# A change to a kernel

A Trainium2 kernel in raw Bass. Each change is traced through the code before it is run; then its result is given, and at the end why.

## The inputs

From the reference program:

~~~python
kernel_name = 'mk_dlrm_tower_d1_rec_r8_32f0d0'
~~~

The reference program's inputs, by name, type and shape:

~~~text
dense_ctx: float32 [512, 16]
ids: int32 [512, 26]
tbl_0: float32 [1250, 32]
tbl_1: float32 [1250, 32]
tbl_2: float32 [1000, 32]
tbl_3: float32 [1000, 32]
tbl_4: float32 [1000, 32]
tbl_5: float32 [12500, 32]
tbl_6: float32 [12500, 32]
tbl_7: float32 [1250, 32]
tbl_8: float32 [12500, 32]
tbl_9: float32 [1000, 32]
tbl_10: float32 [1000, 32]
tbl_11: float32 [125000, 32]
tbl_12: float32 [125000, 32]
tbl_13: float32 [1250, 32]
tbl_14: float32 [12500, 32]
tbl_15: float32 [12500, 32]
tbl_16: float32 [12500, 32]
tbl_17: float32 [1000, 32]
tbl_18: float32 [125000, 32]
tbl_19: float32 [125000, 32]
tbl_20: float32 [125000, 32]
tbl_21: float32 [12500, 32]
tbl_22: float32 [12500, 32]
tbl_23: float32 [1000, 32]
tbl_24: float32 [125000, 32]
tbl_25: float32 [12500, 32]
W_top1: float32 [272, 512]
b_top1: float32 [512]
W_top2: float32 [512, 256]
b_top2: float32 [256]
W_top3: float32 [256, 1]
L0_rec_W1: float32 [128, 26, 26]
L0_rec_b1: float32 [128]
L0_rec_W2: float32 [128, 128, 26]
L0_rec_b2: float32 [128]
~~~

## The kernel

This version passes the check below.

~~~python
from contextlib import ExitStack
import concourse.bass as bass
from concourse import mybir
F32 = mybir.dt.float32
I32 = mybir.dt.int32
ALU = mybir.AluOpType
ACT = mybir.ActivationFunctionType
P = 128
QUARTERS = 4
ROWS = P // QUARTERS
def tri(j):
    return j * (j + 1) // 2
def dlrm_tower(nc, dense, ids, tables, W_top1, b_top1, W_top2, b_top2, W_top3, W1, b1, W2, b2, out):
    BATCH, ND = dense.shape
    NF = ids.shape[1]
    K = tables[0].shape[1]
    H = W1.shape[0]
    H1, H2 = W_top2.shape
    BLOCKS = BATCH // P
    assert H == P and K == P // QUARTERS and BATCH % P == 0 and H1 % P == 0 and H2 % P == 0
    M1, M2 = H1 // P, H2 // P
    HALF = NF // 2
    assert NF == 2 * HALF and tri(HALF) + 1 <= 96
    NP = tri(HALF)
    ALONE = 96
    ROWS_OF = [ALONE, ALONE + HALF]
    NCH = 2
    NL = NF + 1
    WIDE = NL * QUARTERS
    PER = 4
    GROUPS = ROWS // PER
    NG = NCH * GROUPS
    RING = 4
    assert PER * WIDE <= 512 and NG % RING == 0
    SHORT, SPLIT, MOVED, HOST = 7, 7, 8, 9
    assert tri(SHORT) <= 32 < tri(SPLIT + 1) <= 64 and tri(MOVED + 1) <= 64 and tri(HOST + 1) <= 64
    MOVES = 5
    N_OWN = HALF - HOST
    PER_CHUNK = N_OWN + HALF
    N_CROSS = (HALF - 1) // QUARTERS
    assert N_CROSS * QUARTERS == HALF - 1
    N_Z1 = NCH + N_CROSS
    N_SLOTS = N_Z1 + NCH * PER_CHUNK
    def own(c, l):
        return N_Z1 + c * PER_CHUNK + l - HOST
    def cross(c, m):
        return N_Z1 + c * PER_CHUNK + N_OWN + m
    STAY = [[(own(c, l), HALF * c + l, tri(l + 1)) for l in range(HOST + 1, HALF)] +
            [(cross(c, m), HALF * (1 - c) + m, NP + 1) for m in range(SPLIT + 2, HALF)] for c in range(NCH)]
    MOVE = [[(cross(c, m), HALF * (1 - c) + m, ALONE + tri(SHORT)) for m in range(SHORT)] +
            [(cross(c, SPLIT), HALF * (1 - c) + SPLIT, P),
             (cross(c, SPLIT + 1), HALF * (1 - c) + SPLIT + 1, ALONE + tri(SPLIT + 1) - 32),
             (own(c, HOST), HALF * c + HOST, 64 + tri(MOVED + 1))] for c in range(NCH)]
    FIRST, SECOND = 3, 9
    EARLY = 3
    JOIN_A = [(0, 0, 3), (0, 3, 6), (0, 6, 9), (0, 9, HALF), (1, 1, 5), (1, 5, 9), (1, 9, HALF)]
    LATE = 2
    SPREAD_TO = [HALF, 19, 23, NF]
    AHEAD = 6
    HIDE = 1
    PACK_AT = [8, 11]
    SPREAD_AT = [12, 13, 14, 15, 22, 23, 24, 25]
    PARTS = [0, HALF, NF]
    CUTS = [0, HALF, NF - 3, NF]
    NCUT = len(CUTS) - 1
    SAME = HALF * (HALF + 1)
    FW = SAME + HALF * HALF + 1
    with ExitStack() as ctx:
        def sb(name, shape, dt=F32):
            return ctx.enter_context(nc.sbuf_tensor(name, shape, dt))
        def bank(name):
            return ctx.enter_context(nc.psum_tensor(name, [P, 512], F32))
        def sem(name):
            return ctx.enter_context(nc.semaphore(name))
        idx = sb("idx", [P, BLOCKS + 1, NF], I32)
        idx_now = sb("idx_now", [P, NF], I32)
        emb = sb("emb", [P, NF, K])
        embT = sb("embT", [P, ROWS, NF])
        diag = sb("diag", [P, ROWS, NF + 1, QUARTERS])
        pairs = [sb(f"pairs{c}", [P, ROWS, ROWS_OF[c]]) for c in range(NCH)]
        room_t = sb("room_t", [P, NCH, NL, P])
        T = [room_t[:, c, :, :] for c in range(NCH)]
        w2t = room_t[:, :, :, :].rearrange("p c l h -> p (c l) h")[:, 0:NF, :]
        across = sb("across", [P, N_CROSS, P])
        w1_nat = sb("w1_nat", [P, NF, NF])
        w1f = sb("w1f", [P, FW])
        F = sb("F", [P, NF, FW])
        same = F[:, :, 0:SAME].rearrange("p c (r s) -> p c r s", s=HALF + 1)
        mixed = F[:, :, SAME:FW - 1].rearrange("p c (b a) -> p c b a", a=HALF)
        room_w = sb("room_w", [P, max(N_SLOTS * P, H * NF)])
        w2_nat = room_w[:, 0:H * NF].rearrange("p (i l) -> p i l", l=NF)
        w12 = room_w[:, 0:N_SLOTS * P].rearrange("p (s h) -> p s h", h=P)
        w12t = sb("w12t", [P, N_SLOTS, P])
        zero = sb("zero", [P, 1])
        one = sb("one", [P, 1])
        top1 = sb("top1", [P, 2, H1])
        top1d = sb("top1d", [ND + 1, H1])
        top2 = sb("top2", [P, M1, H2])
        top3 = sb("top3", [P, M2])
        b2_sb = sb("b2_sb", [P, 1])
        kb2 = sb("kb2", [P, 1])
        bt2 = sb("bt2", [P, M2])
        dense_nat = sb("dense_nat", [P, BLOCKS, ND + 1])
        denseT = sb("denseT", [ND + 1, BLOCKS, P])
        ident = sb("ident", [P, P])
        z = sb("z", [P, 2, P])
        h1 = sb("h1", [P, M1, P])
        h2 = sb("h2", [P, M2, P])
        y = sb("y", [1, P])
        ring = [bank(f"ring{n}") for n in range(RING)]
        z2_ps = bank("z2_ps")
        z1_ps = bank("z1_ps")
        h1_ps = [bank("h1_ps0"), bank("h1_ps1")]
        turn_ps = [h1_ps[0], h1_ps[1], z1_ps]
        assert M1 % 2 == 0 and M1 // 2 * P <= 512 and M2 == 2
        M1H = M1 // 2
        h2_at = [z2_ps[:, 0:P], z1_ps[:, 0:P]]
        y_ps = z2_ps[0:1, P:2 * P]
        s_ids = sem("s_ids")
        s_w1 = sem("s_w1")
        s_w2 = sem("s_w2")
        s_dense = sem("s_dense")
        s_top = sem("s_top")
        s_ident0 = sem("s_ident0")
        s_ident = sem("s_ident")
        s_idx = sem("s_idx")
        s_emb = [sem(f"s_emb{f}") for f in range(NF)]
        s_room = sem("s_room")
        s_set = sem("s_set")
        s_clear = sem("s_clear")
        s_w1f0 = sem("s_w1f0")
        s_w1f = sem("s_w1f")
        s_turned = sem("s_turned")
        s_pairs = sem("s_pairs")
        s_fold = sem("s_fold")
        s_packed = sem("s_packed")
        s_w12t = sem("s_w12t")
        s_kb2 = sem("s_kb2")
        s_diag_act = sem("s_diag_act")
        s_diag = sem("s_diag")
        s_dT_ps = sem("s_dT_ps")
        s_dT = sem("s_dT")
        s_w2t_ps = sem("s_w2t_ps")
        s_w2t = sem("s_w2t")
        s_F_ps = sem("s_F_ps")
        s_F = sem("s_F")
        s_w12_ps = sem("s_w12_ps")
        s_w12 = sem("s_w12")
        s_T_ps = sem("s_T_ps")
        s_T = sem("s_T")
        s_z2_ps = sem("s_z2_ps")
        s_z1_ps = sem("s_z1_ps")
        s_z2 = sem("s_z2")
        s_z1 = sem("s_z1")
        s_h1_ps = sem("s_h1_ps")
        s_h1 = sem("s_h1")
        s_h2_ps = sem("s_h2_ps")
        s_h2 = sem("s_h2")
        s_y_ps = sem("s_y_ps")
        s_y = sem("s_y")
        s_out = sem("s_out")
        GROUP_ENDS = [0, N_Z1 + N_OWN, N_Z1 + PER_CHUNK, N_SLOTS]
        W12_BATCHES = [[range(n, min(n + 4, end)) for n in range(first, end, 4)]
                       for first, end in zip(GROUP_ENDS, GROUP_ENDS[1:])]
        BATCH_0 = [0, len(W12_BATCHES[0]), len(W12_BATCHES[0]) + len(W12_BATCHES[1])]
        N_BATCHES = BATCH_0[-1] + len(W12_BATCHES[-1])
        assert BATCH_0[1] <= len(turn_ps)
        W12_BANK = [turn_ps[n % len(turn_ps)] for n in range(BATCH_0[2])] + \
                   [ring[n % RING] for n in range(N_BATCHES - BATCH_0[2])]
        AT = GROUPS + GROUPS // 2
        W2_BATCHES = [range(n, min(n + 4, NF)) for n in range(0, NF, 4)]
        NTOP = 7
        block = ctx.enter_context(nc.Block())
        def pack(engine, copy, b, c):
            own_l, cross_l = HALF * c, HALF * (1 - c)
            engine.wait_ge(s_T, NG * b + GROUPS * (c + 1))
            if c == 1:
                alone = T[1][ALONE:ALONE + HALF, HALF:NF, :]
                for q in range(QUARTERS):
                    copy(across[q * ROWS:q * ROWS + HALF, :, :],
                                          alone[:, q * N_CROSS:(q + 1) * N_CROSS, :])
                copy(T[0][ALONE:ALONE + HALF, NF, :], alone[:, HALF - 1, :]).then_inc(s_packed, 1)
            copy(T[c][ALONE:ALONE + tri(SHORT), cross_l:cross_l + SHORT, :],
                                  T[c][0:tri(SHORT), own_l:own_l + SHORT, :])
            copy(T[c][ALONE:P, cross_l + SPLIT, :], T[c][0:32, own_l + SPLIT, :])
            left = tri(SPLIT + 1) - 32
            copy(T[c][ALONE:ALONE + left, cross_l + SPLIT + 1, :],
                                  T[c][32:32 + left, own_l + SPLIT, :]).then_inc(s_packed, 1)
            if c == 1:
                engine.wait_ge(s_packed, MOVES * b + 3)
            copy(T[c][64:64 + tri(MOVED + 1), own_l + HOST, :],
                                  T[c][0:tri(MOVED + 1), own_l + MOVED, :]).then_inc(s_packed, 1)
        @block.sync
        def _(sp):
            sp.dma_start(idx[:, 0:BLOCKS, :], ids.rearrange("(q p) f -> p q f", p=P)).then_inc(s_ids, 16)
            sp.dma_start(room_w[0:P // 2, 0:H * NF], W2.rearrange("h i l -> h (i l)")[0:P // 2, :]).then_inc(s_w2, 16)
            sp.dma_start(w1_nat[:, :, :], W1).then_inc(s_w1, 16)
            sp.dma_start(w1f[:, FW - 1:FW], b1.rearrange("(p o) -> p o", o=1)).then_inc(s_w1, 16)
            sp.dma_start(dense_nat[:, :, 0:ND], dense.rearrange("(q p) d -> p q d", p=P)).then_inc(s_dense, 16)
            sp.wait_ge(s_F_ps, 1)
            sp.dma_start(top1[:, :, :], W_top1[0:2 * P, :].rearrange("(c p) n -> p c n", p=P)).then_inc(s_top, 16)
            sp.dma_start(top1d[0:ND, :], W_top1[2 * P:2 * P + ND, :]).then_inc(s_top, 16)
            sp.dma_start(top1d[ND:ND + 1, :], b_top1.rearrange("(o n) -> o n", o=1)).then_inc(s_top, 16)
            sp.dma_start(top2[:, :, :], W_top2.rearrange("(c p) n -> p c n", p=P)).then_inc(s_top, 16)
            sp.dma_start(b2_sb[:, :], b2.rearrange("(p o) -> p o", o=1)).then_inc(s_top, 16)
            with nc.allow_non_contiguous_dma(reason="a few hundred words"):
                sp.dma_start(bt2[:, :], b_top2.rearrange("(c p) -> p c", p=P)).then_inc(s_top, 16)
                sp.dma_start(top3[:, :], W_top3.rearrange("(c p) o -> p (c o)", p=P)).then_inc(s_top, 16)
            with nc.sync.Fori(0, BLOCKS) as b:
                sp.wait_ge(s_y, b + 1)
                sp.dma_start(out[bass.ds(b * P, P), :].rearrange("p o -> o p"), y[:, :]).then_inc(s_out, 16)
            sp.wait_ge(s_out, 16 * BLOCKS)
        @block.gpsimd
        def _(pool):
            nc.gpsimd.memset(ident[:, :], 0.0).then_inc(s_ident0, 1)
            pool.wait_ge(s_ident0, 1)
            nc.gpsimd.affine_select(out=ident[:, :], in_=ident[:, :], compare_op=ALU.not_equal, fill=1.0, base=0,
                                    pattern=[[-1, P]], channel_multiplier=1).then_inc(s_ident, 1)
            def gathers(b, later):
                for part in range(len(PARTS) - 1):
                    pool.wait_ge(s_idx, b * (len(PARTS) - 1) + part + 1)
                    if later:
                        pool.sem_inc(s_room, 1)
                    for f in range(PARTS[part], PARTS[part + 1]):
                        nc.gpsimd.indirect_dma_start(emb[:, f, :], None, tables[f],
                                                     bass.IndirectOffsetOnAxis(ap=idx_now[:, f:f + 1], axis=0)
                                                     ).then_inc(s_emb[f], 16)
            gathers(0, False)
            with nc.gpsimd.Fori(1, BLOCKS) as b:
                gathers(b, True)
        @block.scalar
        def _(act):
            act.dma_start(room_w[P // 2:P, 0:H * NF], W2.rearrange("h i l -> h (i l)")[P // 2:P, :]).then_inc(s_w2, 16)
            act.wait_ge(s_set, 1)
            nc.scalar.copy(diag[:, :, :, :].rearrange("p r l q -> p (r l q)"),
                           zero[:, 0:1].to_broadcast([P, ROWS * NL * QUARTERS])).then_inc(s_clear, 1)
            nc.scalar.copy(w12t[:, :, :].rearrange("p s n -> p (s n)"),
                           zero[:, 0:1].to_broadcast([P, N_SLOTS * P])).then_inc(s_clear, 1)
            act.wait_ge(s_clear, 1)
            for q in range(QUARTERS):
                last = nc.scalar.copy(diag[q * ROWS:(q + 1) * ROWS, :, NF, q],
                                      one[q * ROWS:(q + 1) * ROWS, 0:1].to_broadcast([ROWS, ROWS]))
            last.then_inc(s_clear, 1)
            act.wait_ge(s_dT_ps, 1)
            nc.scalar.copy(denseT[:, :, :].rearrange("p b (r q) -> p b q r", q=QUARTERS),
                           h1_ps[0][0:ND + 1, :].rearrange("p (b q r) -> p b q r", b=BLOCKS, q=QUARTERS)).then_inc(s_dT, 1)
            def keep_w2t(n):
                batch = W2_BATCHES[n]
                act.wait_ge(s_w2t_ps, n + 1)
                nc.scalar.copy(w2t[:, batch[0]:batch[-1] + 1, :], turn_ps[n % 2 + 1][:, 0:len(batch) * P].rearrange(
                    "p (l h) -> p l h", h=P)).then_inc(s_w2t, 1)
            def spread(b, part, quarters=range(QUARTERS)):
                f0, f1 = CUTS[part], CUTS[part + 1]
                for q in quarters:
                    quarter = slice(q * ROWS, (q + 1) * ROWS)
                    if q == 0:
                        act.wait_ge(s_turned, NF * b + f1)
                    last = nc.scalar.copy(diag[quarter, :, f0:f1, q], embT[quarter, :, f0:f1])
                    if q == QUARTERS - 1:
                        last.then_inc(s_diag_act, 1)
            keep_w2t(0)
            keep_w2t(1)
            for c in range(NF):
                act.wait_ge(s_F_ps, c + 1)
                nc.scalar.copy(F[:, c, :], ring[c % RING][:, 0:FW]).then_inc(s_F, 1)
                if c % 4 == 3 and c // 4 + 2 < len(W2_BATCHES):
                    keep_w2t(c // 4 + 2)
                if c in SPREAD_AT:
                    part, q = divmod(SPREAD_AT.index(c), QUARTERS)
                    spread(0, part, [q])
            for part in range(len(SPREAD_AT) // QUARTERS, NCUT):
                spread(0, part)
            def keep_T(b, first, end):
                for n in range(first, end):
                    c, g = divmod(n, GROUPS)
                    act.wait_ge(s_T_ps, NG * b + n + 1)
                    rows = ROWS_OF[c]
                    src = ring[n % RING][0:rows, 0:PER * WIDE].rearrange("p (r l q) -> p l r q", r=PER, q=QUARTERS)
                    dst = T[c][0:rows, :, g * PER * QUARTERS:(g + 1) * PER * QUARTERS].rearrange(
                        "p l (r q) -> p l r q", q=QUARTERS)
                    nc.scalar.copy(dst, src).then_inc(s_T, 1)
            def keep_z1(b):
                act.wait_ge(s_z1_ps, b + 1)
                nc.scalar.copy(z[:, 0, :], z1_ps[:, 0:P]).then_inc(s_z1, 1)
            def keep_z2(b):
                act.wait_ge(s_z2_ps, b + 1)
                nc.scalar.activation(z[:, 1, :], z2_ps[:, 0:P], ACT.Identity, bias=kb2[:, 0:1]).then_inc(s_z2, 1)
            def relu1(b):
                for half in range(2):
                    act.wait_ge(s_h1_ps, 2 * b + half + 1)
                    nc.scalar.activation(h1[:, half * M1H:(half + 1) * M1H, :], h1_ps[half][:, 0:M1H * P].rearrange(
                        "p (m n) -> p m n", n=P), ACT.Relu).then_inc(s_h1, 1)
            def relu2(b):
                for m in range(M2):
                    act.wait_ge(s_h2_ps, M2 * b + m + 1)
                    nc.scalar.activation(h2[:, m, :], h2_at[m], ACT.Relu,
                                         bias=bt2[:, m:m + 1]).then_inc(s_h2, 1)
            def keep_y(b, later=True):
                act.wait_ge(s_y_ps, b + 1)
                if later:
                    act.wait_ge(s_out, 16 * b)
                nc.scalar.copy(y[:, :].rearrange("p (q r) -> p r q", q=QUARTERS),
                               y_ps.rearrange("p (r q) -> p r q", q=QUARTERS)).then_inc(s_y, 1)
            def keep_w12(group):
                for n, slots in enumerate(W12_BATCHES[group], BATCH_0[group]):
                    act.wait_ge(s_w12_ps, n + 1)
                    nc.scalar.copy(w12[:, slots[0]:slots[-1] + 1, :], W12_BANK[n][:, 0:len(slots) * P].rearrange(
                        "p (s h) -> p s h", h=P)).then_inc(s_w12, 1)
            keep_w12(0)
            keep_T(0, 0, AT)
            keep_w12(1)
            keep_T(0, AT, NG)
            act.wait_ge(s_top, 16 * NTOP)
            nc.scalar.mul(kb2[:, :], b2_sb[:, :], float(K)).then_inc(s_kb2, 1)
            pack(act, nc.scalar.copy, 0, 0)
            pack(act, nc.scalar.copy, 0, 1)
            keep_w12(2)
            act.wait_ge(s_kb2, 1)
            spread(1, 0)
            keep_z1(0)
            for part in range(1, NCUT - 1):
                spread(1, part)
            keep_z2(0)
            spread(1, NCUT - 1)
            relu1(0)
            relu2(0)
            def block_after(b, later=True):
                keep_T(b, 0, HIDE)
                keep_y(b - 1, later)
                keep_T(b, HIDE, NG)
                keep_z1(b)
                keep_z2(b)
                relu1(b)
                relu2(b)
            block_after(1, False)
            with nc.scalar.Fori(2, BLOCKS) as b:
                block_after(b)
            keep_y(BLOCKS - 1)
        @block.vector
        def _(dve):
            nc.vector.memset(zero[:, :], 0.0)
            nc.vector.memset(one[:, :], 1.0).then_inc(s_set, 1)
            nc.vector.memset(dense_nat[:, :, ND:ND + 1], 1.0)
            nc.vector.memset(idx[:, BLOCKS, :], 0)
            nc.vector.memset(across[:, :, :], 0.0)
            for c in range(NCH):
                nc.vector.memset(pairs[c][:, :, NP:NP + 1], 1.0)
                last = nc.vector.memset(pairs[c][:, :, NP + 1:ALONE], 0.0)
            last.then_inc(s_set, 1)
            dve.wait_ge(s_ids, 16)
            for part in range(len(PARTS) - 1):
                fields = slice(PARTS[part], PARTS[part + 1])
                nc.vector.tensor_copy(idx_now[:, fields], idx[:, 0, fields]).then_inc(s_idx, 1)
            def turn(b, f):
                dve.wait_ge(s_emb[f], 16 * (b + 1))
                nc.vector.transpose(embT[:, :, f], emb[:, f, :]).then_inc(s_turned, 1)
                if f + 1 in PARTS:
                    fields = slice(PARTS[PARTS.index(f + 1) - 1], f + 1)
                    ids_next = idx[:, bass.ds(b + 1, 1), fields].rearrange("p o f -> p (o f)")
                    nc.vector.tensor_copy(idx_now[:, fields], ids_next).then_inc(s_idx, 1)
            def multiply(b, f):
                c, j = divmod(f, HALF)
                f0 = HALF * c
                dve.wait_ge(s_turned, NF * b + f + 1)
                last = nc.vector.tensor_tensor(pairs[c][:, :, tri(j):tri(j + 1)], embT[:, :, f0:f + 1],
                                               embT[:, :, f:f + 1].to_broadcast([P, ROWS, j + 1]), ALU.mult)
                if j == HALF - 1:
                    last.then_inc(s_pairs, 1)
            def add_alone():
                nc.vector.tensor_copy(pairs[1][:, :, ALONE:ALONE + HALF], embT[:, :, 0:HALF])
            def spread(b, f0, f1):
                for q in range(QUARTERS):
                    quarter = slice(q * ROWS, (q + 1) * ROWS)
                    last = nc.vector.tensor_copy(diag[quarter, :, f0:f1, q], embT[quarter, :, f0:f1])
                if f1 == NF:
                    last.then_inc(s_diag, 1)
            def spread(b, f0, f1):
                dve.wait_ge(s_turned, NF * b + f1)
                for q in range(QUARTERS):
                    quarter = slice(q * ROWS, (q + 1) * ROWS)
                    last = nc.vector.tensor_copy(diag[quarter, :, f0:f1, q], embT[quarter, :, f0:f1])
                if f1 == NF:
                    last.then_inc(s_diag, 1)
            def products(b, c, first=0, end=HALF):
                for j in range(first, end + (end == HALF)):
                    f = HALF * c + j
                    if j < HALF:
                        turn(b, f)
                    if j == 0 and c == 1:
                        add_alone()
                    elif j > 0:
                        multiply(b, f - 1)
            def start_block(b):
                dve.wait_ge(s_pairs, NCH * b)
            def start_pairs(b, c):
                dve.wait_ge(s_T_ps, NG * b - NG + GROUPS * (c + 1))
            def work_on(b):
                start_block(b)
                for f in range(NF + 1):
                    if f < NF:
                        turn(b, f)
                    if f == 0:
                        start_pairs(b, 0)
                    elif f == HALF:
                        multiply(b, f - 1)
                        start_pairs(b, 1)
                        add_alone()
                    else:
                        multiply(b, f - 1)
                    if f in PACK_AT:
                        pack(dve, nc.vector.tensor_copy, b - 1, PACK_AT.index(f))
                    if f + 1 in SPREAD_TO:
                        n = SPREAD_TO.index(f + 1)
                        if n == 0:
                            dve.wait_ge(s_T_ps, NG * b)
                        spread(b, SPREAD_TO[n - 1] if n else 0, f + 1)
            def own_rows(c, l0, l1, j, n):
                at = tri(j)
                if l1 <= SHORT:
                    return [(w12t[:, cross(c, l0):cross(c, l1), ALONE + at:ALONE + at + n], 0, n)]
                if l0 == SPLIT:
                    low = max(0, min(n, 32 - at))
                    return [(w12t[:, cross(c, l0 + k):cross(c, l0 + k) + 1, ALONE + at + i0 - 32 * k:ALONE + at + i1 - 32 * k],
                             i0, i1) for k, i0, i1 in ((0, 0, low), (1, low, n)) if i0 < i1]
                if l0 == MOVED:
                    return [(w12t[:, own(c, HOST):own(c, HOST) + 1, 64 + at:64 + at + n], 0, n)]
                return [(w12t[:, own(c, l0):own(c, l1), at:at + n], 0, n)]
            def ranges(l0):
                ends = ((0, SHORT), (SPLIT, MOVED), (MOVED, HOST), (HOST, HALF))
                return [(max(a, l0), b) for a, b in ends if max(a, l0) < b]
            def F_own(c, w, a, b):
                w = slice(HALF * c + w.start, HALF * c + w.stop) if isinstance(w, slice) else HALF * c + w
                if c == 0:
                    return same[:, w, a, b]
                return same[:, w, b, slice(a.start + 1, a.stop + 1) if isinstance(a, slice) else a + 1]
            def join_own(c, step, first=0, end=HALF):
                swap = "p i l -> p l i"
                for j in range(first, end):
                    if step == 0:
                        for l0, l1 in [r for r in ranges(j) if r[0] == j]:
                            for rows, i0, i1 in own_rows(c, j, j + 1, j, j + 1):
                                last = nc.vector.tensor_copy(rows[:, 0, :], F_own(c, j, j, slice(i0, i1)))
                        for l0, l1 in ranges(j + 1):
                            for rows, i0, i1 in own_rows(c, l0, l1, j, j + 1):
                                second = F_own(c, j, slice(l0, l1), slice(i0, i1))
                                last = nc.vector.tensor_tensor(rows, F_own(c, slice(l0, l1), j, slice(i0, i1)),
                                                               second if c == 0 else second.rearrange(swap), ALU.add)
                    elif j > 0:
                        for l0, l1 in ranges(j):
                            for rows, i0, i1 in own_rows(c, l0, l1, j, j):
                                third = F_own(c, slice(i0, i1), slice(l0, l1), j)
                                last = nc.vector.tensor_tensor(rows, rows, third.rearrange(swap), ALU.add)
                return last
            def join_cross(c, step):
                swap = "p i l -> p l i"
                for j in range(HALF):
                    rows = w12t[:, cross(c, 0):cross(c, HALF), tri(j):tri(j) + j + 1]
                    if step == 0 and c == 0:
                        last = nc.vector.tensor_tensor(rows, same[:, HALF:NF, j, 0:j + 1], mixed[:, j, :, 0:j + 1], ALU.add)
                    elif step == 0:
                        last = nc.vector.tensor_tensor(rows, same[:, 0:HALF, 0:j + 1, j + 1],
                                                       mixed[:, HALF + j, 0:j + 1, :].rearrange(swap), ALU.add)
                    elif j > 0:
                        third = mixed[:, 0:j, :, j] if c == 0 else mixed[:, HALF:HALF + j, j, :]
                        rows = rows[:, :, 0:j]
                        last = nc.vector.tensor_tensor(rows, rows, third.rearrange(swap), ALU.add)
                if step == 0:
                    other = slice(HALF * (1 - c), HALF * (2 - c))
                    last = nc.vector.tensor_copy(w12t[:, cross(c, 0):cross(c, HALF), NP:NP + 1], F[:, other, FW - 1:FW])
                return last
            products(0, 0, 0, FIRST)
            dve.wait_ge(s_w1, 32)
            w1_same = w1f[:, 0:SAME].rearrange("p (r s) -> p r s", s=HALF + 1)
            w1_mixed = w1f[:, SAME:FW - 1].rearrange("p (b a) -> p b a", a=HALF)
            turned = w1_nat[:, :, :].rearrange("p a b -> p b a")
            flat = w1_nat[:, :, :].rearrange("p a b -> p (a b)")
            nc.vector.tensor_tensor(w1_mixed, w1_nat[:, HALF:NF, 0:HALF], turned[:, HALF:NF, 0:HALF], ALU.add)
            nc.vector.tensor_tensor(w1_same[:, :, 0:HALF], w1_nat[:, 0:HALF, 0:HALF], turned[:, 0:HALF, 0:HALF],
                                    ALU.add).then_inc(s_w1f0, 1)
            dve.wait_ge(s_w1f0, 1)
            for r in range(HALF):
                b_r = HALF + r
                last = nc.vector.tensor_tensor(w1_same[:, r, r + 1:HALF + 1], w1_nat[:, b_r, b_r:NF],
                                               turned[:, b_r, b_r:NF], ALU.add)
            last.then_inc(s_w1f0, 1)
            dve.wait_ge(s_w1f0, 2)
            nc.vector.tensor_copy(w1f[:, 0:SAME:HALF + 2], flat[:, 0:HALF * (NF + 1) - NF:NF + 1])
            nc.vector.tensor_copy(w1f[:, 1:SAME:HALF + 2], flat[:, HALF * (NF + 1):NF * NF:NF + 1]).then_inc(s_w1f, 1)
            products(0, 0, FIRST, SECOND)
            dve.wait_ge(s_w1f, 1)
            dve.wait_ge(s_clear, 2)
            for j in range(HALF):
                nc.vector.tensor_copy(w12t[:, 0, tri(j):tri(j + 1)], w1_same[:, j, 0:j + 1])
                nc.vector.tensor_copy(w12t[:, 1, tri(j):tri(j + 1)], w1_same[:, 0:j + 1, j + 1])
            nc.vector.tensor_copy(w12t[:, 0, NP:NP + 1], w1f[:, FW - 1:FW])
            nc.vector.tensor_copy(w12t[:, 0, ALONE:ALONE + HALF], w1_mixed[:, HALF - 1, :])
            for q in range(QUARTERS):
                nc.vector.tensor_copy(w12t[:, NCH:N_Z1, q * ROWS:q * ROWS + HALF],
                                      w1_mixed[:, q * N_CROSS:(q + 1) * N_CROSS, :])
            products(0, 0, SECOND)
            products(0, 1, 0, EARLY)
            dve.wait_ge(s_F, HALF)
            f = HALF + EARLY
            for step, first, end in JOIN_A:
                turn(0, f)
                f += 1
                if step == 1 and first == 1:
                    dve.wait_ge(s_fold, 1)
                last = join_own(0, step, first, end)
                if step == 0 and end == HALF:
                    last.then_inc(s_fold, 1)
            last.then_inc(s_w12t, 1)
            waiting = list(range(HALF + EARLY - 1, NF))
            for f in range(f, NF):
                turn(0, f)
                for f1 in waiting[:LATE]:
                    multiply(0, f1)
                waiting = waiting[LATE:]
            for f1 in waiting:
                multiply(0, f1)
            dve.wait_ge(s_F, NF)
            join_cross(0, 0).then_inc(s_fold, 1)
            dve.wait_ge(s_fold, 2)
            join_cross(0, 1).then_inc(s_w12t, 1)
            start_block(1)
            dve.wait_ge(s_diag_act, NCUT)
            start_pairs(1, 0)
            products(1, 0, 0, AHEAD)
            join_cross(1, 0)
            join_own(1, 0).then_inc(s_fold, 1)
            dve.wait_ge(s_fold, 3)
            join_cross(1, 1)
            join_own(1, 1).then_inc(s_w12t, 1)
            products(1, 0, AHEAD)
            for f in range(HALF, NF):
                turn(1, f)
            start_pairs(1, 1)
            add_alone()
            for f in range(HALF, NF):
                multiply(1, f)
            dve.wait_ge(s_diag_act, 2 * NCUT)
            with nc.vector.Fori(2, BLOCKS) as b:
                work_on(b)
            pack(dve, nc.vector.tensor_copy, BLOCKS - 1, 0)
            pack(dve, nc.vector.tensor_copy, BLOCKS - 1, 1)
        @block.tensor
        def _(pe):
            pe.wait_ge(s_ident, 1)
            pe.wait_ge(s_dense, 16)
            pe.wait_ge(s_set, 2)
            for b in range(BLOCKS):
                last = nc.tensor.transpose(h1_ps[0][0:ND + 1, b * P:(b + 1) * P], dense_nat[:, b, :], ident[:, :])
            last.then_inc(s_dT_ps, 1)
            pe.wait_ge(s_w2, 32)
            def turn_w2(n):
                batch = W2_BATCHES[n]
                if n >= 2:
                    pe.wait_ge(s_w2t, n - 1)
                for l in batch:
                    last = nc.tensor.transpose(turn_ps[n % 2 + 1][:, (l - batch[0]) * P:(l - batch[0] + 1) * P],
                                               w2_nat[:, :, l], ident[:, :])
                last.then_inc(s_w2t_ps, 1)
            turn_w2(0)
            turn_w2(1)
            pe.wait_ge(s_w1f, 1)
            for c in range(NF):
                pe.wait_ge(s_w2t, c // 4 + 1)
                if c >= RING:
                    pe.wait_ge(s_F, c - RING + 1)
                nc.tensor.matmul(ring[c % RING][:, 0:FW], w2t[:, c, :], w1f[:, :],
                                 start=True, stop=True).then_inc(s_F_ps, 1)
                if c % 4 == 1 and c // 4 + 2 < len(W2_BATCHES):
                    turn_w2(c // 4 + 2)
            def sums(b, first, end, fresh=False):
                for n in range(first, end):
                    c, g = divmod(n, GROUPS)
                    if n == first:
                        pe.wait_ge(s_pairs, NCH * b + c + 1)
                    if not fresh or n >= RING:
                        pe.wait_ge(s_T, NG * b + n - RING + 1)
                    for i in range(PER):
                        r = g * PER + i
                        last = nc.tensor.matmul(ring[n % RING][0:ROWS_OF[c], i * WIDE:(i + 1) * WIDE], pairs[c][:, r, :],
                                                diag[:, r, :, :], start=True, stop=True)
                    last.then_inc(s_T_ps, 1)
            def turn_w12(group):
                pe.wait_ge(s_w12t, group + 1)
                for n, slots in enumerate(W12_BATCHES[group], BATCH_0[group]):
                    if n in range(len(turn_ps), BATCH_0[2]):
                        pe.wait_ge(s_w12, n + 1 - len(turn_ps))
                    elif n - RING in range(BATCH_0[2], N_BATCHES):
                        pe.wait_ge(s_w12, n + 1 - RING)
                    for i, slot in enumerate(slots):
                        last = nc.tensor.transpose(W12_BANK[n][:, i * P:(i + 1) * P], w12t[:, slot, :], ident[:, :])
                    last.then_inc(s_w12_ps, 1)
            def add_z2(c, slots, first=False, last=False):
                for i, (slot, l, k) in enumerate(slots):
                    done = nc.tensor.matmul(z2_ps[:, 0:P], w12[0:k, slot, :], T[c][0:k, l, :],
                                            start=(first and i == 0), stop=(last and i == len(slots) - 1))
                return done
            def weigh_chunk0(b):
                pe.wait_ge(s_T, NG * b + NG)
                add_z2(0, STAY[0], first=True)
                pe.wait_ge(s_packed, MOVES * b + 2)
                add_z2(0, MOVE[0])
            def weigh_z1(b):
                pe.wait_ge(s_packed, MOVES * b + 3)
                o = z1_ps[:, 0:P]
                k = ALONE + HALF
                nc.tensor.matmul(o, w12[0:k, 0, :], T[0][0:k, NF, :], start=True, stop=False)
                nc.tensor.matmul(o, w12[0:NP, 1, :], T[1][0:NP, NF, :], start=False, stop=False)
                for i in range(N_CROSS):
                    last = nc.tensor.matmul(o, w12[0:k, NCH + i, :], across[0:k, i, :], start=False,
                                            stop=(i == N_CROSS - 1))
                last.then_inc(s_z1_ps, 1)
            def weigh_chunk1(b):
                add_z2(1, STAY[1])
                pe.wait_ge(s_packed, MOVES * (b + 1))
                add_z2(1, MOVE[1], last=True).then_inc(s_z2_ps, 1)
            def h1_at(m):
                return h1_ps[m // M1H][:, m % M1H * P:(m % M1H + 1) * P]
            def layer1_dense(dense_block):
                for m in range(M1):
                    nc.tensor.matmul(h1_at(m), top1d[:, m * P:(m + 1) * P], dense_block, start=(m % M1H == 0), stop=False)
            def layer1(b):
                for part, ready in ((0, s_z1), (1, s_z2)):
                    pe.wait_ge(ready, b + 1)
                    for m in range(M1):
                        last = nc.tensor.matmul(h1_at(m), top1[:, part, m * P:(m + 1) * P], z[:, part, :], start=False,
                                                stop=(part == 1 and m % M1H == M1H - 1))
                        if part == 1 and m % M1H == M1H - 1:
                            last.then_inc(s_h1_ps, 1)
            def layer2(b):
                for half in range(2):
                    pe.wait_ge(s_h1, 2 * b + half + 1)
                    for m in range(M2):
                        for c in range(half * M1H, (half + 1) * M1H):
                            last = nc.tensor.matmul(h2_at[m], top2[:, c, m * P:(m + 1) * P], h1[:, c, :],
                                                    start=(c == 0), stop=(c == M1 - 1))
                        if half == 1:
                            last.then_inc(s_h2_ps, 1)
            def layer3(b):
                for m in range(M2):
                    pe.wait_ge(s_h2, M2 * b + m + 1)
                    last = nc.tensor.matmul(y_ps, top3[:, m:m + 1], h2[:, m, :], start=(m == 0), stop=(m == M2 - 1))
                last.then_inc(s_y_ps, 1)
            pe.wait_ge(s_dT, 1)
            pe.wait_ge(s_w2t, len(W2_BATCHES))
            turn_w12(0)
            pe.wait_ge(s_F, NF)
            pe.wait_ge(s_clear, 3)
            pe.wait_ge(s_diag_act, NCUT)
            sums(0, 0, GROUPS, True)
            sums(0, GROUPS, AT)
            turn_w12(1)
            sums(0, AT, NG)
            pe.wait_ge(s_w12, BATCH_0[2])
            pe.wait_ge(s_top, 16 * NTOP)
            layer1_dense(denseT[:, 0, :])
            weigh_chunk0(0)
            turn_w12(2)
            weigh_z1(0)
            pe.wait_ge(s_w12, N_BATCHES)
            weigh_chunk1(0)
            layer1(0)
            layer2(0)
            def block_after(b):
                sums(b, 0, HIDE)
                layer3(b - 1)
                sums(b, HIDE, GROUPS)
                sums(b, GROUPS, NG)
                layer1_dense(denseT[:, bass.ds(b, 1), :].rearrange("p o n -> p (o n)"))
                weigh_chunk0(b)
                weigh_z1(b)
                weigh_chunk1(b)
                layer1(b)
                layer2(b)
            pe.wait_ge(s_diag_act, 2 * NCUT)
            block_after(1)
            with nc.tensor.Fori(2, BLOCKS) as b:
                pe.wait_ge(s_diag, b - 1)
                block_after(b)
            layer3(BLOCKS - 1)
def kernel(**inputs):
    import numpy as np
    import concourse.bacc as bacc
    from concourse.bass_utils import run_bass_kernel_spmd as run
    nc = bacc.Bacc("TRN2", target_bir_lowering=False, num_devices=1)
    arrays, aps = {}, {}
    for name, value in inputs.items():
        a = np.ascontiguousarray(value)
        arrays[f"in_{name}"] = a
        aps[name] = nc.dram_tensor(f"in_{name}", a.shape, mybir.dt.from_np(a.dtype), kind="ExternalInput").ap()
    batch, fields = aps["ids"].shape
    out = nc.dram_tensor("out_y", (batch, 1), F32, kind="ExternalOutput").ap()
    dlrm_tower(nc, aps["dense_ctx"], aps["ids"], [aps[f"tbl_{f}"] for f in range(fields)],
               aps["W_top1"], aps["b_top1"], aps["W_top2"], aps["b_top2"], aps["W_top3"],
               aps["L0_rec_W1"], aps["L0_rec_b1"], aps["L0_rec_W2"], aps["L0_rec_b2"], out)
    return run(nc, [arrays], core_ids=[0]).results[0]["out_y"]
~~~

## The check

Each version is built for the chip and then run in the instruction-level simulator with its race detector on. The run must end, and the outputs must be finite and agree with the reference within bounds. A version can fail by a data race, a semaphore race, a deadlock, NaN or inf, wrong values, a read of memory that it has not written, or a refusal by the build. The simulator fills memory that was never written with NaN and refuses most reads of bytes that still belong to an earlier tile.

## Change 1, to the kernel above

~~~diff
--- before.py
+++ after.py
@@ -216,18 +216,20 @@
             pool.wait_ge(s_ident0, 1)
             nc.gpsimd.affine_select(out=ident[:, :], in_=ident[:, :], compare_op=ALU.not_equal, fill=1.0, base=0,
                                     pattern=[[-1, P]], channel_multiplier=1).then_inc(s_ident, 1)
-            def gathers(b, later):
+            def gather(f, rows):
+                nc.gpsimd.indirect_dma_start(emb[:, f, :], None, tables[f],
+                                             bass.IndirectOffsetOnAxis(ap=rows, axis=0)).then_inc(s_emb[f], 16)
+            def gathers(b):
                 for part in range(len(PARTS) - 1):
-                    pool.wait_ge(s_idx, b * (len(PARTS) - 1) + part + 1)
-                    if later:
-                        pool.sem_inc(s_room, 1)
+                    pool.wait_ge(s_idx, (b - 1) * (len(PARTS) - 1) + part + 1)
+                    pool.sem_inc(s_room, 1)
                     for f in range(PARTS[part], PARTS[part + 1]):
-                        nc.gpsimd.indirect_dma_start(emb[:, f, :], None, tables[f],
-                                                     bass.IndirectOffsetOnAxis(ap=idx_now[:, f:f + 1], axis=0)
-                                                     ).then_inc(s_emb[f], 16)
-            gathers(0, False)
+                        gather(f, idx_now[:, f:f + 1])
+            pool.wait_ge(s_ids, 16)
+            for f in range(NF):
+                gather(f, idx[:, 0, f:f + 1])
             with nc.gpsimd.Fori(1, BLOCKS) as b:
-                gathers(b, True)
+                gathers(b)
         @block.scalar
         def _(act):
             act.dma_start(room_w[P // 2:P, 0:H * NF], W2.rearrange("h i l -> h (i l)")[P // 2:P, :]).then_inc(s_w2, 16)
@@ -309,10 +311,10 @@
             keep_w12(0)
             keep_T(0, 0, AT)
             keep_w12(1)
+            pack(act, nc.scalar.copy, 0, 0)
             keep_T(0, AT, NG)
             act.wait_ge(s_top, 16 * NTOP)
             nc.scalar.mul(kb2[:, :], b2_sb[:, :], float(K)).then_inc(s_kb2, 1)
-            pack(act, nc.scalar.copy, 0, 0)
             pack(act, nc.scalar.copy, 0, 1)
             keep_w12(2)
             act.wait_ge(s_kb2, 1)
@@ -347,10 +349,6 @@
                 nc.vector.memset(pairs[c][:, :, NP:NP + 1], 1.0)
                 last = nc.vector.memset(pairs[c][:, :, NP + 1:ALONE], 0.0)
             last.then_inc(s_set, 1)
-            dve.wait_ge(s_ids, 16)
-            for part in range(len(PARTS) - 1):
-                fields = slice(PARTS[part], PARTS[part + 1])
-                nc.vector.tensor_copy(idx_now[:, fields], idx[:, 0, fields]).then_inc(s_idx, 1)
             def turn(b, f):
                 dve.wait_ge(s_emb[f], 16 * (b + 1))
                 nc.vector.transpose(embT[:, :, f], emb[:, f, :]).then_inc(s_turned, 1)
@@ -401,19 +399,18 @@
                         turn(b, f)
                     if f == 0:
                         start_pairs(b, 0)
-                    elif f == HALF:
-                        multiply(b, f - 1)
-                        start_pairs(b, 1)
-                        add_alone()
-                    else:
-                        multiply(b, f - 1)
-                    if f in PACK_AT:
-                        pack(dve, nc.vector.tensor_copy, b - 1, PACK_AT.index(f))
                     if f + 1 in SPREAD_TO:
                         n = SPREAD_TO.index(f + 1)
                         if n == 0:
                             dve.wait_ge(s_T_ps, NG * b)
                         spread(b, SPREAD_TO[n - 1] if n else 0, f + 1)
+                    if f > 0:
+                        multiply(b, f - 1)
+                    if f == HALF:
+                        start_pairs(b, 1)
+                        add_alone()
+                    if f in PACK_AT:
+                        pack(dve, nc.vector.tensor_copy, b - 1, PACK_AT.index(f))
             def own_rows(c, l0, l1, j, n):
                 at = tri(j)
                 if l1 <= SHORT:
@@ -599,7 +596,7 @@
                                             start=(first and i == 0), stop=(last and i == len(slots) - 1))
                 return done
             def weigh_chunk0(b):
-                pe.wait_ge(s_T, NG * b + NG)
+                pe.wait_ge(s_T, NG * b + GROUPS)
                 add_z2(0, STAY[0], first=True)
                 pe.wait_ge(s_packed, MOVES * b + 2)
                 add_z2(0, MOVE[0])
@@ -614,6 +611,7 @@
                                             stop=(i == N_CROSS - 1))
                 last.then_inc(s_z1_ps, 1)
             def weigh_chunk1(b):
+                pe.wait_ge(s_T, NG * b + NG)
                 add_z2(1, STAY[1])
                 pe.wait_ge(s_packed, MOVES * (b + 1))
                 add_z2(1, MOVE[1], last=True).then_inc(s_z2_ps, 1)
@@ -623,13 +621,14 @@
                 for m in range(M1):
                     nc.tensor.matmul(h1_at(m), top1d[:, m * P:(m + 1) * P], dense_block, start=(m % M1H == 0), stop=False)
             def layer1(b):
-                for part, ready in ((0, s_z1), (1, s_z2)):
-                    pe.wait_ge(ready, b + 1)
-                    for m in range(M1):
-                        last = nc.tensor.matmul(h1_at(m), top1[:, part, m * P:(m + 1) * P], z[:, part, :], start=False,
-                                                stop=(part == 1 and m % M1H == M1H - 1))
-                        if part == 1 and m % M1H == M1H - 1:
-                            last.then_inc(s_h1_ps, 1)
+                for half in range(2):
+                    for part, ready in ((0, s_z1), (1, s_z2)):
+                        if half == 0:
+                            pe.wait_ge(ready, b + 1)
+                        for m in range(half * M1H, (half + 1) * M1H):
+                            last = nc.tensor.matmul(h1_at(m), top1[:, part, m * P:(m + 1) * P], z[:, part, :],
+                                                    start=False, stop=(part == 1 and m % M1H == M1H - 1))
+                    last.then_inc(s_h1_ps, 1)
             def layer2(b):
                 for half in range(2):
                     pe.wait_ge(s_h1, 2 * b + half + 1)
@@ -669,15 +668,16 @@
                 layer3(b - 1)
                 sums(b, HIDE, GROUPS)
                 sums(b, GROUPS, NG)
-                layer1_dense(denseT[:, bass.ds(b, 1), :].rearrange("p o n -> p (o n)"))
                 weigh_chunk0(b)
                 weigh_z1(b)
                 weigh_chunk1(b)
                 layer1(b)
                 layer2(b)
+            layer1_dense(denseT[:, 1, :])
             pe.wait_ge(s_diag_act, 2 * NCUT)
             block_after(1)
             with nc.tensor.Fori(2, BLOCKS) as b:
+                layer1_dense(denseT[:, bass.ds(b, 1), :].rearrange("p o n -> p (o n)"))
                 pe.wait_ge(s_diag, b - 1)
                 block_after(b)
             layer3(BLOCKS - 1)
~~~

### Trace

1. The diff, hunk by hunk.
 - Pool: block 0 gathers take offsets from `idx[:, 0, f:f+1]` after `s_ids`. Later blocks use `idx_now`, with waits on `s_idx` two lower.
 - ACT: `pack(act, ..., 0, 0)` moves before `keep_T(0, AT, NG)` (T[0], `s_packed`).
 - DVE: the first `idx_now` copies, their two `s_idx` increments and the `s_ids` wait go.
 - DVE `work_on`: `spread` comes before `multiply`.
 - PE `weigh_chunk0` waits for `s_T >= NG*b + GROUPS`; `weigh_chunk1` gets `NG*b + NG`.
 - PE `layer1` runs half by half (`h1_ps`, `s_h1_ps`).
 - PE `layer1_dense` for b >= 1 moves ahead of block b's sums.

2. Constants: N_CROSS = (HALF-1)/4 and the assertions on tri fit HALF = 13, NF = 26. Hence NP = 91, ROWS_OF = [96, 109], GROUPS = 8, NG = 16, AT = 12, RING = 4, N_Z1 = 5, N_OWN = 4, PER_CHUNK = 17, N_SLOTS = 39. GROUP_ENDS = [0, 9, 22, 39], so the groups have 3, 4 and 5 batches; BATCH_0 = [0, 3, 7], N_BATCHES = 12. The dense transposes fill one 512-column bank, giving BLOCKS = 4.

3. Gathers. Can DVE read `idx[:, 1, ...]` before its load lands, now that its own wait is gone? `turn(0, 12)` first passes `dve.wait_ge(s_emb[f], 16)`, and that gather was issued after `pool.wait_ge(s_ids, 16)`. The order is transitive. `turn(0,12)` makes `s_idx` 1 and `turn(0,25)` makes it 2; `gathers(1)` waits for 1 and 2, `gathers(3)` for 5 and 6, produced in block 2. `idx_now` is first written by `turn(0,12)` and `turn(0,25)` before Pool reads either part. Overwriting it in block 1 follows the waits on every `s_emb` of that part. The offset operand is still [P, 1] int32 in SBUF. Closed.

4. The moved pack. `engine.wait_ge(s_T, 8)` is met, as `keep_T(0, 0, 12)` precedes it. It reads T[0] rows 0:45, complete after n = 7, and writes T[0] rows 96:128 and rows 64:109 of l = 9. Later `keep_T(0, 12, 16)` writes T[1] only. `s_packed` becomes 2 earlier; `pack(0,1)` takes it to 5. No cycle arises here, since ACT waits for nothing new.

5. `work_on`. At f = 12, `spread` waits for `s_T_ps >= NG*b` and `s_turned >= NF*b + 13`, so block b-1's sums have read `diag` and the transposes are complete. Packs at f = 8 and 11 come earlier, as before. At f = 13 the order is still `multiply(b, 12)`, `start_pairs(b, 1)`, `add_alone()`. At f = 25 `s_diag` rises before `multiply(b, 24)`; PE separately waits for `s_pairs` in `sums`. The next block's `start_block` waits for the last multiply, which follows the last spread. Closed.

6. `layer1`. `last` after the inner loops is part 1's final matmul of the half, so `s_h1_ps` takes 2b+1 and 2b+2, each once its bank is complete. The second half needs no new wait: `s_z1` and `s_z2` were waited for in half 0. MATMULs complete in program order by the Trainium skill's TensorE page.

7. Early `layer1_dense(b)`. Does it overwrite `h1_ps` while `relu1(b-1)` reads it? It follows `layer2(b-1)`, whose `pe.wait_ge(s_h1, 2 * b + half + 1)` at half = 1 covers both relus. That holds for b = 1, for the first loop trip and for later trips. Nothing else in steady state writes those two banks, so the open accumulation keeps its bits. Closed.

8. `weigh_chunk0` in steady state. T[0] is complete at `s_T = 16b + 8`. z2_ps holds `y_ps`: `keep_y(b-1)` is issued before `keep_T(b, 1, ...)`, and PE's `s_T` wait covers those later copies, so y has been read. `weigh_z1` reads T[1] through `s_packed >= 5b + 3`, which the packer increments after its `s_T >= 16b + 16`. `weigh_chunk1` waits itself. Closed for data in T.

9. What else did the old `s_T >= NG*b + NG` order? In block 0 PE runs:
 `sums(0, AT, NG)`; `wait s_w12 >= 7`; `wait s_top`; `layer1_dense`; `weigh_chunk0(0)`; `turn_w12(2)`.
 `turn_w12(2)` writes `W12_BANK[n]` for n = 7..11, which is `ring[0], ring[1], ring[2], ring[3], ring[0]`. Those banks last held sums 12, 13, 14 and 15, which ACT reads in `keep_T(0, 12, 16)`, via `src = ring[n % RING]`. Formerly `s_T >= 16` at `weigh_chunk0(0)` stood between.

10. Does some other wait supply that order? Each in turn:
 - `sums(0, 12, 16)` at n = 15 waits for `s_T >= 12`: covers reads 0..11 only.
 - `s_w12 >= 7` is met by `keep_w12(1)`, before `keep_T(0, AT, NG)`.
 - `s_top` comes from DMAs issued by SP after `s_F_ps >= 1`.
 - `weigh_chunk0(0)`: `s_T >= 8`, and `s_packed >= 2`, which the moved pack supplies before `keep_T(0, 12, 16)`.
 - In `turn_w12(2)`, n = 7..10 lie outside `range(3, 7)` and n - 4 = 3..6 is outside `range(7, 12)`: no `s_w12` wait. Only n = 11 waits, for `s_w12 >= 8`.

11. There remains `pe.wait_ge(s_w12t, 3)`. DVE's third increment follows `start_block(1)` (its own `s_pairs`), `s_diag_act >= NCUT` (ACT's spread of block 0, earlier than `keep_T`), `start_pairs(1, 0)` (`s_T_ps >= 8`, PE's own), `s_emb` waits for block 1, and `s_fold`. None follows an ACT read of sums 12..15. `start_pairs(1, 1)` comes after the increment and concerns PE only.

12. So PE's transposes into ring[0..3] and ACT's four copies out of the same banks have no order. DVE's joins may make `s_w12t` late in time, but no edge results. The Trainium skill's PSUM page treats a TensorE write and a ScalarE read in one bank and quadrant at once as a collision, and asks for semaphores by bank. If the transpose comes first, sums are also lost.

13. Weighing: the gathers, the pack, `work_on`, `layer1` and the early dense layer all close. The narrowed wait together with the moved pack removes the only edge guarding the reuse of the ring in `turn_w12(2)`. The missing edge is present on every schedule, so the race detector should report an unordered PSUM write against ACT's read before any output is compared.

Verdict before the run: it fails with a data race (chance of passing: 4 in 100).

### Result

The version failed with a data race.

~~~text
PsumBankConflict: PSUM bank conflict (core 0): PE WRITE(ring0) and the earlier Activation READ(ring0) both use PSUM bank 0, partitions 0-31, and nothing orders them: the earlier instruction is Activation instruction #77 and engine PE is only synchronized with Activation instructions through #76.
Prior Instruction I-402 : ACT TensorCopy wait:S[s_T_ps]>=13 out=[dt.float32@room_t_set+3520:[[6912, 109], [128, 27], [1, 16]]] in=[dt.float32@ring0_set:[[512, 109], [4, 27], [108, 4], [1, 4]]]  update:S[s_T]++1
Current Instruction I-1624 :  PE Matmult wait:S[s_w12t]>=3 out=[dt.float32@ring0_set:[[512, 128], [1, 128]]] in=[dt.float32@ident_set:[[128, 128], [1, 128]], dt.float32@w12t_set+2816:[[4992, 128], [1, 128]]] start_tensor_calc=True stop_tensor_calc=True is_transpose=True tile_size=(128, 128) tile_position=(0, 0) 
~~~

## Trying a fix

Steps 9 to 12 found this fault: I-1624, the first transpose of `turn_w12(2)`, writes ring0 after only `s_w12t >= 3`, while Activation's I-402, sum 12's copy, is unordered. PE must wait for `s_T >= NG` before it reuses the four banks; `weigh_chunk0` can stay narrowed.

~~~diff
--- before.py
+++ after.py
@@ -658,4 +658,5 @@
             layer1_dense(denseT[:, 0, :])
             weigh_chunk0(0)
+            pe.wait_ge(s_T, NG)
             turn_w12(2)
             weigh_z1(0)
~~~

In block 0 `s_T` reaches 16 only after Activation has copied sums 12 to 15 out of all four ring banks. PE has issued those sums before this wait, and Activation's copies need nothing that PE does later, so no cycle arises. The moved pack and the early dense layer stay in place. The remaining risk is a second unordered pair in the other moved parts; their waits close in the code. Chance of passing: 93 in 100.

The patched version passed the check.

The run confirms that the added wait cures the fault; the patched version was not run on a chip. "PE must wait for `s_T >= NG`" is too strong for the first transpose: `ring[0]` needs a count of 13, and 16 is needed at `ring[3]`. The patch gives up overlap of batches 7 to 9 with the later copies. Per-bank waits in `turn_w12` would keep it. The other hunks passed together; none was run alone.

## Why change 1 failed

The deciding rule is on the Trainium skill's PSUM page: accesses by two engines to one bank and quadrant must be ordered. Before the change two waits of PE did this, `s_T` at `NG*b + NG`, and `s_packed` at 2 from a pack that stood after `keep_T(0, AT, NG)`. A chip would be exposed as well: overlap raises a collision with wrong reads, and an early transpose overwrites sums. Chip not run.

The trace in hindsight. The forecast before the first run was right. Steps 9 to 11 decided it and hold: the bank map, the absent `s_w12` wait for batches 7 to 10, and the search of every remaining wait. Step 13 rightly names both halves of the change, but its "the only edge" is loose: the old kernel had two, since either old placement alone ordered the first reuse. Step 3 closed the `idx` read through `s_emb`, and the patched version passes without a direct `s_ids` wait on DVE, so the checker accepts that indirect order.

To carry over. When a wait is lowered, or a producer's increments are moved ahead of other work on its engine, list every later reuse of buffers that either one ordered by side effect, such as ring banks reused for transposes, and for each find an order that remains, direct or through other engines, or add a wait.
